# A change to a kernel

A Trainium2 kernel in Tile for eight cores. Each change is traced through the code before it is run; then its result is given, and at the end why.

## The inputs

From the reference program:

~~~python
kernel_name = 'mk_adj_resnorm_d1_adj_r2_1f7e69'
_drawn_inputs = setup_float32
def setup_float32(seed: int=0):
    np.random.seed(seed)
    _w = jnp.asarray
    def _rec_inputs():
        import jax
        import jax.numpy as jnp
        _gk = jax.random.key(0)
        x = -0.0001071 + 1.001 * jax.random.normal(jax.random.fold_in(_gk, 1), (8, 1500, 64), jnp.float32)
        _w = (1.0 + jnp.arange(1500, dtype=jnp.float32)) ** (-0.5)
        _w = _w / _w.mean()
        _pij = jnp.clip(0.0106667 * _w[:, None] * _w[None, :], 0.0, 1.0)
        _a = jax.random.uniform(jax.random.fold_in(_gk, 2), (8, 1500, 1500)) < _pij
        _af = _a.astype(jnp.float32)
        adj = _af
        return (x, adj)
    x, adj = _rec_inputs()
    def _L0_gnn_setup():
        import jax, jax.numpy as jnp
        import numpy as np
        B, N, F = (2, 1500, 64)
        H, OUT, ATT = (4, 16, 16)
        DENSITY = 0.01
        key = jax.random.key(0)
        ks = jax.random.split(key, 6)
        h = jax.random.normal(ks[0], (B, N, F), dtype=jnp.float32)
        a = (jax.random.uniform(ks[1], (B, N, N)) < DENSITY).astype(jnp.float32)
        glorot = lambda k, shape: jax.random.uniform(k, shape, jnp.float32, -1.0, 1.0) * jnp.sqrt(6.0 / (shape[-2] + shape[-1]))
        kernel = glorot(ks[2], (H, F, OUT))
        attention_kernel = glorot(ks[3], (H, F, ATT))
        attention_kernel_2 = glorot(ks[4], (H, F, ATT))
        bias = jax.random.normal(ks[5], (1, 1, H, OUT), dtype=jnp.float32) * 0.01
        return {'h': h, 'a': a, 'kernel': kernel, 'attention_kernel': attention_kernel, 'attention_kernel_2': attention_kernel_2, 'bias': bias}
    _L0_gnn_all = _L0_gnn_setup()
    _L0_gnn_in = {k: v for k, v in _L0_gnn_all.items() if k in ('kernel', 'attention_kernel', 'attention_kernel_2', 'bias')}
    del _L0_gnn_all
    return {'x': x, 'adj': adj, 'L0_gnn_kernel': _L0_gnn_in['kernel'], 'L0_gnn_attention_kernel': _L0_gnn_in['attention_kernel'], 'L0_gnn_attention_kernel_2': _L0_gnn_in['attention_kernel_2'], 'L0_gnn_bias': _L0_gnn_in['bias']}
def setup_float32(seed=0):
    import zlib
    import numpy as np
    out = dict(_drawn_inputs(seed))
    spreads = {}
    factors = {'L0_gnn_bias': 7.56}
    for name, (base, spread) in spreads.items():
        noise = np.random.default_rng([zlib.crc32(name.encode()), seed]).standard_normal(out[name].shape)
        drawn = base * np.exp(spread * noise) if base else spread * noise
        out[name] = jnp.asarray(drawn.astype(out[name].dtype))
    for name, factor in factors.items():
        out[name] = (out[name] * factor).astype(out[name].dtype)
    return out
def setup_inputs():
    return {k: jnp.asarray(v).astype(jnp.bfloat16) for k, v in setup_float32(0).items()}
~~~

## The kernel

This version passes the check below.

~~~python
import concourse.bass as bass
import concourse.tile as tile
from concourse import mybir
F32 = mybir.dt.float32
BF16 = mybir.dt.bfloat16
ACTF = mybir.ActivationFunctionType
OP = mybir.AluOpType
AX = mybir.AxisListType
N = 1500
NT = 12
CH = [(0, 512), (512, 512), (1024, 476)]
PSC = 2.0 ** -11
SHIFT = 25.6
def input_shard_spec():
    b = ("core_a", "core_b", "hbm")
    return {"x": (b, None, None), "adj": (b, None, None)}
def kernel(tc, ins, outs):
    nc = tc.nc
    x, adj = ins["x"], ins["adj"]
    kern, k1, k2, bias = (ins["L0_gnn_kernel"], ins["L0_gnn_attention_kernel"],
                          ins["L0_gnn_attention_kernel_2"], ins["L0_gnn_bias"])
    out = outs[0]
    ms = [min(128 * t, N - 128) for t in range(NT)]
    with (
        tc.sbuf_pool(name="const", bufs=1) as cp,
        tc.sbuf_pool(name="work", bufs=3) as wp,
        tc.sbuf_pool(name="fin", bufs=2) as fp,
        tc.psum_pool(name="zp", bufs=3) as zp,
        tc.psum_pool(name="ap", bufs=1) as ap_,
        tc.psum_pool(name="mp", bufs=1) as mp,
    ):
        xn = cp.tile([128, 3, 4, 64], BF16, name="xn")
        nc.vector.memset(xn[:, 2], 0.0)
        for c, (n0, w) in enumerate(CH):
            nc.scalar.dma_start(out=xn[0:w // 4, c], in_=x[0, n0:n0 + w, :].rearrange("(p j) f -> p j f", j=4))
        ws = cp.tile([65, 4, 32], BF16, name="ws")
        wo = cp.tile([65, 4, 32], BF16, name="wo")
        wf = cp.tile([65, 4, 32], BF16, name="wf")
        for t_, src, cval in ((ws, k1, -8704.0), (wo, k2, 1.0), (wf, kern, 1.0)):
            nc.gpsimd.memset(t_[:], 0.0)
            nc.scalar.dma_start(out=t_[0:64, :, 0:16], in_=src[:, :, :].rearrange("h f d -> f h d"))
            nc.gpsimd.memset(t_[64:65, :, 16:17], cval)
        bb = cp.tile([128, 64], BF16, name="bb")
        nc.scalar.dma_start(out=bb[:], in_=bias[0].rearrange("o h d -> o (h d)").to_broadcast((128, 64)) if False else bias[0, :, :, :].rearrange("o h d -> o (h d)").broadcast_to((128, 64)))
        at = cp.tile([128, NT, 1504], BF16, name="at")
        atx = cp.tile([128, NT, 16], BF16, name="atx")
        for (n0, n1) in ((0, 512), (512, 1024), (1024, 1488)):
            for b0, b1 in ((0, 4), (4, 8), (8, 11)):
                nc.sync.dma_start_transpose(out=at[:, b0:b1, n0:n1], in_=adj[0, n0:n1, 128 * b0:128 * b1])
            nc.sync.dma_start_transpose(out=at[:, 11:12, n0:n1], in_=adj[0, n0:n1, N - 128:N])
        nc.sync.dma_start_transpose(out=atx[:, 0:11, :], in_=adj[0, N - 16:N, 0:1408])
        nc.sync.dma_start_transpose(out=atx[:, 11:12, :], in_=adj[0, N - 16:N, N - 128:N])
        nc.gpsimd.tensor_copy(at[:, :, 1488:1500], atx[:, :, 4:16])
        idb = cp.tile([128, 128], BF16, name="idb")
        nc.gpsimd.memset(idb[:], 0.0)
        nc.gpsimd.affine_select(out=idb[:], in_=idb[:], compare_op=OP.not_equal, fill=1.0, base=0,
                                pattern=[[-1, 128]], channel_multiplier=1)
        idf = cp.tile([128, 128], F32, name="idf")
        nc.gpsimd.tensor_copy(idf[:], idb[:])
        nshift = cp.tile([128, 1], F32, name="nshift")
        nc.vector.memset(nshift[:], 0.2 / PSC)
        mhalf = cp.tile([128, 4], F32, name="mhalf")
        nc.vector.memset(mhalf[:], -0.5)
        xT = cp.tile([65, N], BF16, name="xT")
        nc.gpsimd.memset(xT[64:65, :], 1.0)
        fs1 = cp.tile([128, N], BF16, name="fs1")
        fs2 = cp.tile([128, N], BF16, name="fs2")
        fo = cp.tile([128, N], BF16, name="fo")
        ft = cp.tile([128, NT, 4, 32], BF16, name="ft")
        for c, (n0, w) in enumerate(CH):
            pt = mp.tile([64, 4, 128], BF16, name="pt", tag="m")
            for j in range(4):
                nc.tensor.transpose(pt[:, j, :], xn[:, c, j, :], idb[:])
            nc.vector.tensor_copy(xT[0:64, n0:n0 + w].rearrange("f (p j) -> f j p", j=4), pt[:, :, 0:w // 4])
        for c, (n0, w) in enumerate(CH):
            pp = zp.tile([128, 2, 512], F32, name="pp", tag="z")
            nc.tensor.matmul(pp[:, 0, 0:w], lhsT=ws[:].rearrange("f h d -> f (h d)"), rhs=xT[:, n0:n0 + w], start=True, stop=True)
            nc.tensor.matmul(pp[:, 1, 0:w], lhsT=wo[:].rearrange("f h d -> f (h d)"), rhs=xT[:, n0:n0 + w], start=True, stop=True)
            nc.scalar.mul(fs1[:, n0:n0 + w], pp[:, 0, 0:w], PSC)
            nc.vector.tensor_copy(fo[:, n0:n0 + w], pp[:, 1, 0:w])
            nc.scalar.mul(fs2[:, n0:n0 + w], pp[:, 0, 0:w], PSC * 0.25)
        for g in range(3):
            pf = zp.tile([128, 4, 4, 32], F32, name="pf", tag="z")
            for k in range(4):
                t = 4 * g + k
                nc.tensor.matmul(pf[:, k].rearrange("p h d -> p (h d)"), lhsT=xT[:, ms[t]:ms[t] + 128],
                                 rhs=wf[:].rearrange("f h d -> f (h d)"), start=True, stop=True)
            nc.vector.tensor_copy(ft[:, 4 * g:4 * g + 4], pf[:])
        nc.vector.memset(ft[0:36, 11], 0.0)
        res = cp.tile([128, 3, 4, 64], BF16, name="res")
        nc.vector.memset(res[:, 2], 0.0)
        u = 0
        for c, (n0, w) in enumerate(CH):
            agg = ap_.tile([128, 512], F32, name="agg", tag="agg")
            for t in range(NT):
                for p in range(2):
                    z = zp.tile([128, 2, 512], F32, name="z", tag="z")
                    for i in range(2):
                        h = 2 * p + i
                        nc.tensor.matmul(z[:, i, 0:w], lhsT=fo[32 * h:32 * h + 16, ms[t]:ms[t] + 128],
                                         rhs=fs1[32 * h:32 * h + 16, n0:n0 + w], start=True, stop=True)
                    wt = wp.tile([128, 2, 512], BF16, name="wt", tag="wt", bufs=4)
                    am = at[:, t:t + 1, n0:n0 + w].to_broadcast((128, 2, w)) if False else at[:, t:t + 1, n0:n0 + w].broadcast_to((128, 2, w))
                    onact = u % 8 == 7
                    if onact:
                        nc.scalar.activation(z[:, :, 0:w], z[:, :, 0:w], ACTF.Relu)
                    else:
                        nc.vector.scalar_tensor_tensor(z[:, :, 0:w], z[:, :, 0:w], 0.0, am, OP.max, OP.add)
                    for i in range(2):
                        h = 2 * p + i
                        nc.tensor.matmul(z[:, i, 0:w], lhsT=fo[32 * h:32 * h + 17, ms[t]:ms[t] + 128],
                                         rhs=fs2[32 * h:32 * h + 17, n0:n0 + w], start=False, stop=True,
                                         skip_group_check=True)
                    if onact:
                        w0 = wp.tile([128, 2, 512], BF16, name="w0", tag="w0", bufs=2)
                        nc.scalar.activation(w0[:, :, 0:w], z[:, :, 0:w], ACTF.Exp, scale=0.2 / PSC, bias=nshift[:])
                        nc.gpsimd.tensor_tensor(wt[:, :, 0:w], w0[:, :, 0:w], am, OP.mult)
                    else:
                        nc.scalar.activation(wt[:, :, 0:w], z[:, :, 0:w], ACTF.Exp, scale=0.2 / PSC)
                    for i in range(2):
                        h = 2 * p + i
                        nc.tensor.matmul(agg[32 * h:32 * h + 32, 0:w], lhsT=ft[:, t, h, :], rhs=wt[:, i, 0:w],
                                         start=(t == 0), stop=(t == NT - 1), skip_group_check=True)
                    u += 1
            np_ = w // 4
            asb = fp.tile([128, 512], F32, name="asb")
            nc.vector.tensor_copy(asb[:, 0:w], agg[:, 0:w])
            T = mp.tile([128, 4, 4, 32], F32, name="T", tag="m")
            for j in range(4):
                nc.tensor.transpose(T[0:np_, j].rearrange("p h d -> p (h d)"),
                                    asb[:, 0:w].rearrange("q (p j) -> q j p", j=4)[:, j, :], idf[:])
            rc = fp.tile([128, 4, 4, 1], F32, name="rc")
            nc.vector.tensor_scalar_max(rc[0:np_], T[0:np_, :, :, 16:17], 1e-30)
            nc.vector.reciprocal(rc[0:np_], rc[0:np_])
            y = fp.tile([128, 4, 64], F32, name="y")
            yv = y[:].rearrange("p j (h d) -> p j h d", h=4)
            nc.vector.tensor_tensor(yv[0:np_], T[0:np_, :, :, 0:16], rc[0:np_].broadcast_to((np_, 4, 4, 16)), OP.mult)
            bbv = bb[0:np_].rearrange("p (o d) -> p o d", o=1).broadcast_to((np_, 4, 64))
            nc.vector.tensor_tensor(y[0:np_], y[0:np_], bbv, OP.add)
            nc.vector.scalar_tensor_tensor(y[0:np_], y[0:np_], 0.0, xn[0:np_, c], OP.max, OP.add)
            st = fp.tile([128, 4], F32, name="st")
            nc.vector.reduce_sum(st[0:np_], y[0:np_], axis=AX.X)
            nc.vector.tensor_scalar_mul(st[0:np_], st[0:np_], 1.0 / 64)
            sv = lambda a: a[0:np_].rearrange("p (j o) -> p j o", o=1).broadcast_to((np_, 4, 64))
            nc.vector.tensor_tensor(y[0:np_], y[0:np_], sv(st), OP.subtract)
            sq = fp.tile([128, 4, 64], F32, name="sq")
            nc.vector.tensor_tensor(sq[0:np_], y[0:np_], y[0:np_], OP.mult)
            vr = fp.tile([128, 4], F32, name="vr")
            nc.vector.reduce_sum(vr[0:np_], sq[0:np_], axis=AX.X)
            nc.vector.tensor_scalar(vr[0:np_], vr[0:np_], 1.0 / 64, 1e-5, OP.mult, OP.add)
            rs = fp.tile([128, 4], F32, name="rs")
            nc.gpsimd.tensor_tensor(rs[0:np_], vr[0:np_], mhalf[0:np_], OP.pow)
            nc.vector.tensor_tensor(res[0:np_, c], y[0:np_], sv(rs), OP.mult)
        every = cp.tile([128, 8, 768], BF16, name="every")
        with tc.collective(replica_groups=[list(range(8))], shared_outs=[every[:]], sems=1) as cc:
            (recv,) = cc.sems
            inc = cc.remote_dma_broadcast_einops(every[:], res[:].rearrange("p c j d -> p (c j d)"), remote_sem=recv, repeat="R p f -> S p R f")
            cc.wait_inc(recv, inc, acquire=[every[:]])
        for c, (n0, w) in enumerate(CH):
            for b in range(8):
                eng = nc.sync if b % 2 else nc.scalar
                eng.dma_start(out=out[b, n0:n0 + w, :].rearrange("(p j) d -> p j d", j=4),
                              in_=every[0:w // 4, b, 256 * c:256 * c + 256].rearrange("p (j d) -> p j d", j=4))
~~~

## The check

Each version is built for the chip and then run in the instruction-level simulator with its race detector on. The run must end, and the outputs must be finite and agree with the reference within bounds. A version can fail by a data race, a semaphore race, a deadlock, NaN or inf, wrong values, a read of memory that it has not written, or a refusal by the build. The simulator fills memory that was never written with NaN and refuses most reads of bytes that still belong to an earlier tile. Tile gives a tile its slot at its first write; tiles of one tag take their slots in the order in which the code first writes them, while other ready work may be reordered; a deadlock over slots is found when the kernel is built.

## Change 1, to the kernel above

~~~diff
--- before.py
+++ after.py
@@ -6,158 +6,341 @@
 ACTF = mybir.ActivationFunctionType
 OP = mybir.AluOpType
 AX = mybir.AxisListType
+ET = mybir.EngineType
 N = 1500
 NT = 12
 CH = [(0, 512), (512, 512), (1024, 476)]
+MS = [min(128 * t, N - 128) for t in range(NT)]
 PSC = 2.0 ** -11
-SHIFT = 25.6
+ESC = 0.2 / PSC
 def input_shard_spec():
     b = ("core_a", "core_b", "hbm")
     return {"x": (b, None, None), "adj": (b, None, None)}
+def _units():
+    pats = {
+        0: [2, 2, "ft0", 2, 2, "fo1", 2, 2, "ft1", 2, 2, "fo2", 2, 2, "ft2", 2, 2, 2, "fs1", 2, 2, 2, "fs2",
+            2, 2, 2, 1, 2, 2, 2, 1, 2, 2],
+        1: [1, 2, 2, 2, 1, 2, 2, 2, "T0", 2, 2, 2, 1, 2, 2, 2, 1, 2, 2, 2, 1, 2, 2, 2, 1, 2, 2, 2, 1],
+        2: [2, 2, 2, 1, 2, 2, 2, "T1", 2, 2, 2, 1, 2, 2, 2, 1, 2, 2, 2, 1, 2, 2, 2, 1, 2, 2, 1],
+    }
+    units = []
+    for c in range(3):
+        heads = [(t, h) for t in range(NT) for h in range(4)]
+        for it in pats[c]:
+            if isinstance(it, int):
+                take, heads = heads[:it], heads[it:]
+                if take:
+                    units.append(("H", c, take))
+            elif it[0] == "T":
+                units.append(("T", int(it[1])))
+            else:
+                units.append(("P", it[:2], int(it[2])))
+        while heads:
+            take, heads = heads[:2], heads[2:]
+            units.append(("H", c, take))
+    return units
 def kernel(tc, ins, outs):
     nc = tc.nc
     x, adj = ins["x"], ins["adj"]
     kern, k1, k2, bias = (ins["L0_gnn_kernel"], ins["L0_gnn_attention_kernel"],
                           ins["L0_gnn_attention_kernel_2"], ins["L0_gnn_bias"])
     out = outs[0]
-    ms = [min(128 * t, N - 128) for t in range(NT)]
     with (
         tc.sbuf_pool(name="const", bufs=1) as cp,
         tc.sbuf_pool(name="work", bufs=3) as wp,
         tc.sbuf_pool(name="fin", bufs=2) as fp,
-        tc.psum_pool(name="zp", bufs=3) as zp,
+        tc.psum_pool(name="z2", bufs=3) as z2p,
+        tc.psum_pool(name="z1", bufs=1) as z1p,
         tc.psum_pool(name="ap", bufs=1) as ap_,
-        tc.psum_pool(name="mp", bufs=1) as mp,
+        tc.manual_schedule(engines={ET.PE, ET.Activation, ET.DVE}),
     ):
         xn = cp.tile([128, 3, 4, 64], BF16, name="xn")
-        nc.vector.memset(xn[:, 2], 0.0)
-        for c, (n0, w) in enumerate(CH):
-            nc.scalar.dma_start(out=xn[0:w // 4, c], in_=x[0, n0:n0 + w, :].rearrange("(p j) f -> p j f", j=4))
         ws = cp.tile([65, 4, 32], BF16, name="ws")
         wo = cp.tile([65, 4, 32], BF16, name="wo")
         wf = cp.tile([65, 4, 32], BF16, name="wf")
-        for t_, src, cval in ((ws, k1, -8704.0), (wo, k2, 1.0), (wf, kern, 1.0)):
-            nc.gpsimd.memset(t_[:], 0.0)
-            nc.scalar.dma_start(out=t_[0:64, :, 0:16], in_=src[:, :, :].rearrange("h f d -> f h d"))
-            nc.gpsimd.memset(t_[64:65, :, 16:17], cval)
-        bb = cp.tile([128, 64], BF16, name="bb")
-        nc.scalar.dma_start(out=bb[:], in_=bias[0].rearrange("o h d -> o (h d)").to_broadcast((128, 64)) if False else bias[0, :, :, :].rearrange("o h d -> o (h d)").broadcast_to((128, 64)))
+        nc.vector.memset(ws[:], 0.0)
+        nc.vector.memset(wo[:], 0.0)
+        nc.vector.memset(wf[:], 0.0)
+        nc.vector.memset(xn[:, 2], 0.0)
+        def loadx(eng, c):
+            n0, w = CH[c]
+            eng.dma_start(out=xn[0:w // 4, c], in_=x[0, n0:n0 + w, :].rearrange("(p j) f -> p j f", j=4))
+        loadx(nc.sync, 0)
+        nc.scalar.dma_start(out=ws[0:64, :, 0:16], in_=k1[:, :, :].rearrange("h f d -> f h d"))
+        nc.sync.dma_start(out=wo[0:64, :, 0:16], in_=k2[:, :, :].rearrange("h f d -> f h d"))
+        loadx(nc.scalar, 1)
+        loadx(nc.sync, 2)
+        nc.scalar.dma_start(out=wf[0:64, :, 0:16], in_=kern[:, :, :].rearrange("h f d -> f h d"))
+        nc.scalar.dma_start(out=wf[64:65, :, 0:16], in_=bias[0, :, :, :])
         at = cp.tile([128, NT, 1504], BF16, name="at")
         atx = cp.tile([128, NT, 16], BF16, name="atx")
-        for (n0, n1) in ((0, 512), (512, 1024), (1024, 1488)):
-            for b0, b1 in ((0, 4), (4, 8), (8, 11)):
+        first = [(0, 1), (1, 4), (4, 8), (8, 11)]
+        rest = [(0, 4), (4, 8), (8, 11)]
+        for ci, (n0, n1) in enumerate(((0, 512), (512, 1024), (1024, 1488))):
+            for b0, b1 in (first if ci == 0 else rest):
                 nc.sync.dma_start_transpose(out=at[:, b0:b1, n0:n1], in_=adj[0, n0:n1, 128 * b0:128 * b1])
             nc.sync.dma_start_transpose(out=at[:, 11:12, n0:n1], in_=adj[0, n0:n1, N - 128:N])
         nc.sync.dma_start_transpose(out=atx[:, 0:11, :], in_=adj[0, N - 16:N, 0:1408])
         nc.sync.dma_start_transpose(out=atx[:, 11:12, :], in_=adj[0, N - 16:N, N - 128:N])
-        nc.gpsimd.tensor_copy(at[:, :, 1488:1500], atx[:, :, 4:16])
+        warm = cp.tile([128, 512], BF16, name="warm")
+        nc.vector.memset(warm[:], 0.0)
         idb = cp.tile([128, 128], BF16, name="idb")
         nc.gpsimd.memset(idb[:], 0.0)
         nc.gpsimd.affine_select(out=idb[:], in_=idb[:], compare_op=OP.not_equal, fill=1.0, base=0,
                                 pattern=[[-1, 128]], channel_multiplier=1)
-        idf = cp.tile([128, 128], F32, name="idf")
-        nc.gpsimd.tensor_copy(idf[:], idb[:])
-        nshift = cp.tile([128, 1], F32, name="nshift")
-        nc.vector.memset(nshift[:], 0.2 / PSC)
-        mhalf = cp.tile([128, 4], F32, name="mhalf")
-        nc.vector.memset(mhalf[:], -0.5)
-        xT = cp.tile([65, N], BF16, name="xT")
-        nc.gpsimd.memset(xT[64:65, :], 1.0)
-        fs1 = cp.tile([128, N], BF16, name="fs1")
-        fs2 = cp.tile([128, N], BF16, name="fs2")
-        fo = cp.tile([128, N], BF16, name="fo")
-        ft = cp.tile([128, NT, 4, 32], BF16, name="ft")
-        for c, (n0, w) in enumerate(CH):
-            pt = mp.tile([64, 4, 128], BF16, name="pt", tag="m")
-            for j in range(4):
-                nc.tensor.transpose(pt[:, j, :], xn[:, c, j, :], idb[:])
-            nc.vector.tensor_copy(xT[0:64, n0:n0 + w].rearrange("f (p j) -> f j p", j=4), pt[:, :, 0:w // 4])
-        for c, (n0, w) in enumerate(CH):
-            pp = zp.tile([128, 2, 512], F32, name="pp", tag="z")
-            nc.tensor.matmul(pp[:, 0, 0:w], lhsT=ws[:].rearrange("f h d -> f (h d)"), rhs=xT[:, n0:n0 + w], start=True, stop=True)
-            nc.tensor.matmul(pp[:, 1, 0:w], lhsT=wo[:].rearrange("f h d -> f (h d)"), rhs=xT[:, n0:n0 + w], start=True, stop=True)
-            nc.scalar.mul(fs1[:, n0:n0 + w], pp[:, 0, 0:w], PSC)
-            nc.vector.tensor_copy(fo[:, n0:n0 + w], pp[:, 1, 0:w])
-            nc.scalar.mul(fs2[:, n0:n0 + w], pp[:, 0, 0:w], PSC * 0.25)
-        for g in range(3):
-            pf = zp.tile([128, 4, 4, 32], F32, name="pf", tag="z")
-            for k in range(4):
-                t = 4 * g + k
-                nc.tensor.matmul(pf[:, k].rearrange("p h d -> p (h d)"), lhsT=xT[:, ms[t]:ms[t] + 128],
-                                 rhs=wf[:].rearrange("f h d -> f (h d)"), start=True, stop=True)
-            nc.vector.tensor_copy(ft[:, 4 * g:4 * g + 4], pf[:])
-        nc.vector.memset(ft[0:36, 11], 0.0)
-        res = cp.tile([128, 3, 4, 64], BF16, name="res")
-        nc.vector.memset(res[:, 2], 0.0)
-        u = 0
-        for c, (n0, w) in enumerate(CH):
-            agg = ap_.tile([128, 512], F32, name="agg", tag="agg")
-            for t in range(NT):
-                for p in range(2):
-                    z = zp.tile([128, 2, 512], F32, name="z", tag="z")
-                    for i in range(2):
-                        h = 2 * p + i
-                        nc.tensor.matmul(z[:, i, 0:w], lhsT=fo[32 * h:32 * h + 16, ms[t]:ms[t] + 128],
-                                         rhs=fs1[32 * h:32 * h + 16, n0:n0 + w], start=True, stop=True)
-                    wt = wp.tile([128, 2, 512], BF16, name="wt", tag="wt", bufs=4)
-                    am = at[:, t:t + 1, n0:n0 + w].to_broadcast((128, 2, w)) if False else at[:, t:t + 1, n0:n0 + w].broadcast_to((128, 2, w))
-                    onact = u % 8 == 7
-                    if onact:
-                        nc.scalar.activation(z[:, :, 0:w], z[:, :, 0:w], ACTF.Relu)
+        cc4 = cp.tile([128, 4], F32, name="cc4")
+        nc.gpsimd.memset(cc4[:], 0.0)
+        nc.gpsimd.affine_select(out=cc4[:], in_=cc4[:], compare_op=OP.not_equal, fill=-1.0625, base=-16,
+                                pattern=[[-32, 4]], channel_multiplier=1)
+        nc.gpsimd.tensor_copy(at[:, :, 1488:1500], atx[:, :, 4:16])
+        ccol = cp.tile([128, 1], F32, name="ccol")
+        nc.vector.reduce_sum(ccol[:], cc4[:], axis=AX.X)
+        eshift = cp.tile([128, 1], F32, name="eshift")
+        nc.vector.memset(eshift[:], ESC)
+        epsc = cp.tile([128, 1], F32, name="epsc")
+        nc.vector.memset(epsc[:], 1e-5)
+        nc.vector.memset(wo[64:65, :, 16:17], 1.0)
+        nc.vector.memset(wf[64:65, :, 16:17], 1.0)
+        xT = [cp.tile([65, 512], BF16, name=f"xT{c}") for c in range(3)]
+        for c in range(3):
+            nc.vector.memset(xT[c][64:65, :], 1.0)
+        tb = cp.tile([65, 128], BF16, name="tb")
+        fs1 = [cp.tile([128, 512], BF16, name=f"fs1{c}") for c in range(3)]
+        fs2 = [cp.tile([128, 512], BF16, name=f"fs2{c}") for c in range(3)]
+        fo = [cp.tile([128, 512], BF16, name=f"fo{c}") for c in range(3)]
+        ft = [cp.tile([128, 4, 4, 32], BF16, name=f"ft{c}") for c in range(3)]
+        res = [cp.tile([128, 4, 64], BF16, name=f"res{c}") for c in range(3)]
+        nc.gpsimd.memset(res[2][:], 0.0)
+        tl = fp.tile([128, 1], F32, name="tl")
+        nc.scalar.activation(tl[:], eshift[:], ACTF.Ln)
+        nc.scalar.activation(tl[:], tl[:], ACTF.Exp, scale=-1.0)
+        def flat(wt_):
+            return wt_[:].rearrange("f h d -> f (h d)")
+        wz = z2p.tile([128, 2, 512], F32, name="wz", tag="z2")
+        for i in range(6):
+            nc.tensor.matmul(wz[:, i % 2, :], lhsT=warm[:, 0:128], rhs=warm[:], start=True, stop=True)
+        pt = z2p.tile([64, 3, 4, 128], BF16, name="pt", tag="z2")
+        for c in range(3):
+            for j in range(4):
+                nc.tensor.transpose(pt[:, c, j, :], xn[:, c, j, :], idb[:])
+        def evx(eng, c, j0, j1):
+            w4 = CH[c][1] // 4
+            o = xT[c][0:64, 0:4 * w4].rearrange("f (p j) -> f j p", j=4)[:, j0:j1]
+            i = pt[:, c, j0:j1, 0:w4]
+            eng(o, i)
+        evx(nc.vector.tensor_copy, 0, 0, 2)
+        evx(nc.scalar.copy, 0, 2, 4)
+        evx(nc.scalar.copy, 1, 0, 4)
+        evx(nc.vector.tensor_copy, 2, 0, 4)
+        nc.vector.tensor_scalar_mul(tb[64:65, :], wf[64:65].rearrange("f h d -> f (h d)"), 1e-30)
+        def proj(dst, w_, c):
+            w = CH[c][1]
+            nc.tensor.matmul(dst[:, 0:w], lhsT=flat(w_), rhs=xT[c][:, 0:w], start=True, stop=True)
+        def mkfs2(c):
+            w = CH[c][1]
+            nc.gpsimd.tensor_scalar(fs2[c][:, 0:w], fs1[c][:, 0:w], 0.25, ccol[:], OP.mult, OP.add)
+        pp = z2p.tile([128, 2, 512], F32, name="pp", tag="z2")
+        proj(pp[:, 0], ws, 0)
+        proj(pp[:, 1], wo, 0)
+        nc.scalar.mul(fs1[0][:], pp[:, 0, :], PSC)
+        nc.vector.tensor_copy(fo[0][:], pp[:, 1, :])
+        mkfs2(0)
+        units = _units()
+        U = len(units)
+        s1 = [k for k, u in enumerate(units) if u[0] == "H" and len(u[2]) == 1]
+        onact = set(s1)
+        st = [dict() for _ in units]
+        agg = [None] * 3
+        asb = [None] * 3
+        pending = []
+        def mslice(t):
+            if t < 11:
+                return t // 4, 128 * (t % 4)
+            return 2, MS[11] - 1024
+        def emit_S(k):
+            u = units[k]
+            if u[0] == "H":
+                _, c, hs = u
+                w = CH[c][1]
+                z = (z2p if len(hs) == 2 else z1p).tile([128, len(hs), 512], F32, name="z", tag=f"z{len(hs)}")
+                st[k]["z"] = z
+                for i, (t, h) in enumerate(hs):
+                    fc, o = mslice(t)
+                    nc.tensor.matmul(z[:, i, 0:w], lhsT=fo[fc][32 * h:32 * h + 32, o:o + 128],
+                                     rhs=fs1[c][32 * h:32 * h + 32, 0:w], start=True, stop=True)
+            elif u[0] == "P":
+                z = z1p.tile([128, 512], F32, name="pz", tag="z1")
+                st[k]["z"] = z
+                if u[1] == "ft":
+                    g = u[2]
+                    for q in range(4):
+                        fc, o = mslice(4 * g + q)
+                        nc.tensor.matmul(z[:, 128 * q:128 * q + 128], lhsT=xT[fc][:, o:o + 128], rhs=flat(wf),
+                                         start=True, stop=True)
+                else:
+                    proj(z, wo if u[1] == "fo" else ws, u[2])
+            else:
+                c = u[1]
+                T = z1p.tile([128, 4, 4, 32], BF16, name="T", tag="z1")
+                st[k]["z"] = T
+                transT(c, T)
+        def transT(c, T):
+            n0, w = CH[c]
+            for j in range(4):
+                nc.tensor.transpose(T[0:w // 4, j].rearrange("p h d -> p (h d)"),
+                                    asb[c][:, 0:w].rearrange("q (p j) -> q j p", j=4)[:, j, :], idb[:])
+        def amask(k):
+            _, c, hs = units[k]
+            n0, w = CH[c]
+            t0, t1 = hs[0][0], hs[-1][0]
+            a = at[:, t0:t1 + 1, n0:n0 + w]
+            if len(hs) == 2 and t0 == t1:
+                a = a.broadcast_to((128, 2, w))
+            return a
+        def emit_relu(k):
+            _, c, hs = units[k]
+            w = CH[c][1]
+            z = st[k]["z"]
+            if k in onact:
+                nc.scalar.activation(z[:, :, 0:w], z[:, :, 0:w], ACTF.Relu)
+            else:
+                nc.vector.scalar_tensor_tensor(z[:, :, 0:w], z[:, :, 0:w], 0.0, amask(k), OP.max, OP.add)
+        def emit_S2(k):
+            _, c, hs = units[k]
+            w = CH[c][1]
+            z = st[k]["z"]
+            for i, (t, h) in enumerate(hs):
+                fc, o = mslice(t)
+                nc.tensor.matmul(z[:, i, 0:w], lhsT=fo[fc][32 * h:32 * h + 32, o:o + 128],
+                                 rhs=fs2[c][32 * h:32 * h + 32, 0:w], start=False, stop=True, skip_group_check=True)
+        def emit_exp(k):
+            _, c, hs = units[k]
+            w = CH[c][1]
+            z = st[k]["z"]
+            L = len(hs)
+            wt = wp.tile([128, L, 512], BF16, name="wt", tag=f"wt{L}", bufs=8 if L == 2 else 4)
+            if k in onact:
+                w0 = wp.tile([128, L, 512], BF16, name="w0", tag="w0", bufs=2)
+                nc.scalar.activation(w0[:, :, 0:w], z[:, :, 0:w], ACTF.Exp, scale=ESC, bias=eshift[:])
+                nc.gpsimd.tensor_tensor(wt[:, :, 0:w], w0[:, :, 0:w], amask(k), OP.mult)
+            else:
+                nc.scalar.activation(wt[:, :, 0:w], z[:, :, 0:w], ACTF.Exp, scale=ESC)
+            st[k]["wt"] = wt
+            for i, (t, h) in enumerate(hs):
+                pending.append((k, c, t, h, wt[:, i, 0:w]))
+        def emit_G(item):
+            k, c, t, h, wv = item
+            w = CH[c][1]
+            if agg[c] is None:
+                agg[c] = ap_.tile([128, 512], F32, name="agg", tag="agg")
+                nc.tensor.matmul(agg[c][:, 0:w], lhsT=tb[64:65, :], rhs=xT[c][64:65, 0:w], start=True, stop=False,
+                                 skip_group_check=True)
+            if t == 11:
+                lhsT = ft[2][:, 3, h, :]
+            else:
+                lhsT = ft[t // 4][:, t % 4, h, :]
+            nc.tensor.matmul(agg[c][32 * h:32 * h + 32, 0:w], lhsT=lhsT, rhs=wv, start=False,
+                             stop=(t == NT - 1), skip_group_check=True)
+        def emit_asb(c):
+            w = CH[c][1]
+            asb[c] = fp.tile([128, 512], BF16, name="asb")
+            if c == 2:
+                hw = w // 2
+                nc.vector.tensor_copy(asb[c][:, 0:hw], agg[c][:, 0:hw])
+                nc.scalar.copy(asb[c][:, hw:w], agg[c][:, hw:w])
+            else:
+                nc.vector.tensor_copy(asb[c][:, 0:w], agg[c][:, 0:w])
+        def finalize(c, T):
+            P = CH[c][1] // 4
+            rc = fp.tile([128, 16, 1], F32, name="rc")
+            Tm = T[0:P].rearrange("p j h d -> p (j h) d")
+            nc.vector.reciprocal(rc[0:P], Tm[:, :, 16:17])
+            y = fp.tile([128, 4, 64], F32, name="y")
+            yv = y[0:P].rearrange("p j (h d) -> p (j h) d", h=4)
+            nc.vector.scalar_tensor_tensor(yv, Tm[:, :, 0:16], 0.0, rc[0:P].broadcast_to((P, 16, 16)), OP.max, OP.mult)
+            nc.vector.tensor_tensor(y[0:P], y[0:P], xn[0:P, c], OP.add)
+            bs = fp.tile([128, 4, 6], F32, name="bs")
+            mv = fp.tile([128, 4, 2], F32, name="mv")
+            for j in range(4):
+                nc.vector.bn_stats(bs[0:P, j], y[0:P, j])
+            for j in range(4):
+                nc.vector.bn_aggr(mv[0:P, j], bs[0:P, j])
+            rs = fp.tile([128, 4, 1], F32, name="rs")
+            nc.scalar.activation(rs[0:P], mv[0:P, :, 1:2], ACTF.Ln, bias=epsc[0:P])
+            nc.scalar.activation(rs[0:P], rs[0:P], ACTF.Exp, scale=-0.5)
+            for j in range(4):
+                nc.vector.tensor_scalar(res[c][0:P, j], y[0:P, j], mv[0:P, j, 0:1], rs[0:P, j], OP.subtract, OP.mult)
+        every = [cp.tile([128, 8, 256], BF16, name=f"every{c}") for c in range(3)]
+        def exchange(c):
+            n0, w = CH[c]
+            with tc.collective(replica_groups=[list(range(8))], shared_outs=[every[c][:]], sems=1) as cc:
+                (recv,) = cc.sems
+                inc = cc.remote_dma_broadcast_einops(every[c][:], res[c][:].rearrange("p j d -> p (j d)"),
+                                                     remote_sem=recv, repeat="R p f -> S p R f")
+                cc.wait_inc(recv, inc, acquire=[every[c][:]])
+            nc.sync.dma_start(out=out[:, n0:n0 + w, :].rearrange("b (p j) d -> p b (j d)", j=4),
+                              in_=every[c][0:w // 4])
+        last = {c: max(k for k, u in enumerate(units) if u[0] == "H" and u[1] == c) for c in range(3)}
+        flushed = -1
+        LEAD = 3
+        for k in range(LEAD):
+            emit_S(k)
+        if 0 in onact:
+            emit_relu(0)
+        for k in range(U + 6):
+            kind = units[k][0] if k < U else None
+            if kind == "H":
+                if k not in onact:
+                    emit_relu(k)
+            for c in range(3):
+                if flushed >= c and asb[c] is None and k >= last[c] + 4:
+                    emit_asb(c)
+            if kind == "H":
+                emit_S2(k)
+            if k + 1 < U and units[k + 1][0] == "H" and k + 1 in onact:
+                emit_relu(k + 1)
+            if kind == "H":
+                emit_exp(k)
+            elif kind == "P":
+                _, what, c = units[k]
+                z = st[k]["z"]
+                if what == "ft":
+                    nc.vector.tensor_copy(ft[c][:].rearrange("p t h d -> p (t h d)"), z[:])
+                    if c == 2:
+                        nc.vector.memset(ft[2][0:36, 3], 0.0)
+                else:
+                    w = CH[c][1]
+                    if what == "fo":
+                        nc.scalar.copy(fo[c][:, 0:w], z[:, 0:w])
                     else:
-                        nc.vector.scalar_tensor_tensor(z[:, :, 0:w], z[:, :, 0:w], 0.0, am, OP.max, OP.add)
-                    for i in range(2):
-                        h = 2 * p + i
-                        nc.tensor.matmul(z[:, i, 0:w], lhsT=fo[32 * h:32 * h + 17, ms[t]:ms[t] + 128],
-                                         rhs=fs2[32 * h:32 * h + 17, n0:n0 + w], start=False, stop=True,
-                                         skip_group_check=True)
-                    if onact:
-                        w0 = wp.tile([128, 2, 512], BF16, name="w0", tag="w0", bufs=2)
-                        nc.scalar.activation(w0[:, :, 0:w], z[:, :, 0:w], ACTF.Exp, scale=0.2 / PSC, bias=nshift[:])
-                        nc.gpsimd.tensor_tensor(wt[:, :, 0:w], w0[:, :, 0:w], am, OP.mult)
-                    else:
-                        nc.scalar.activation(wt[:, :, 0:w], z[:, :, 0:w], ACTF.Exp, scale=0.2 / PSC)
-                    for i in range(2):
-                        h = 2 * p + i
-                        nc.tensor.matmul(agg[32 * h:32 * h + 32, 0:w], lhsT=ft[:, t, h, :], rhs=wt[:, i, 0:w],
-                                         start=(t == 0), stop=(t == NT - 1), skip_group_check=True)
-                    u += 1
-            np_ = w // 4
-            asb = fp.tile([128, 512], F32, name="asb")
-            nc.vector.tensor_copy(asb[:, 0:w], agg[:, 0:w])
-            T = mp.tile([128, 4, 4, 32], F32, name="T", tag="m")
-            for j in range(4):
-                nc.tensor.transpose(T[0:np_, j].rearrange("p h d -> p (h d)"),
-                                    asb[:, 0:w].rearrange("q (p j) -> q j p", j=4)[:, j, :], idf[:])
-            rc = fp.tile([128, 4, 4, 1], F32, name="rc")
-            nc.vector.tensor_scalar_max(rc[0:np_], T[0:np_, :, :, 16:17], 1e-30)
-            nc.vector.reciprocal(rc[0:np_], rc[0:np_])
-            y = fp.tile([128, 4, 64], F32, name="y")
-            yv = y[:].rearrange("p j (h d) -> p j h d", h=4)
-            nc.vector.tensor_tensor(yv[0:np_], T[0:np_, :, :, 0:16], rc[0:np_].broadcast_to((np_, 4, 4, 16)), OP.mult)
-            bbv = bb[0:np_].rearrange("p (o d) -> p o d", o=1).broadcast_to((np_, 4, 64))
-            nc.vector.tensor_tensor(y[0:np_], y[0:np_], bbv, OP.add)
-            nc.vector.scalar_tensor_tensor(y[0:np_], y[0:np_], 0.0, xn[0:np_, c], OP.max, OP.add)
-            st = fp.tile([128, 4], F32, name="st")
-            nc.vector.reduce_sum(st[0:np_], y[0:np_], axis=AX.X)
-            nc.vector.tensor_scalar_mul(st[0:np_], st[0:np_], 1.0 / 64)
-            sv = lambda a: a[0:np_].rearrange("p (j o) -> p j o", o=1).broadcast_to((np_, 4, 64))
-            nc.vector.tensor_tensor(y[0:np_], y[0:np_], sv(st), OP.subtract)
-            sq = fp.tile([128, 4, 64], F32, name="sq")
-            nc.vector.tensor_tensor(sq[0:np_], y[0:np_], y[0:np_], OP.mult)
-            vr = fp.tile([128, 4], F32, name="vr")
-            nc.vector.reduce_sum(vr[0:np_], sq[0:np_], axis=AX.X)
-            nc.vector.tensor_scalar(vr[0:np_], vr[0:np_], 1.0 / 64, 1e-5, OP.mult, OP.add)
-            rs = fp.tile([128, 4], F32, name="rs")
-            nc.gpsimd.tensor_tensor(rs[0:np_], vr[0:np_], mhalf[0:np_], OP.pow)
-            nc.vector.tensor_tensor(res[0:np_, c], y[0:np_], sv(rs), OP.mult)
-        every = cp.tile([128, 8, 768], BF16, name="every")
-        with tc.collective(replica_groups=[list(range(8))], shared_outs=[every[:]], sems=1) as cc:
-            (recv,) = cc.sems
-            inc = cc.remote_dma_broadcast_einops(every[:], res[:].rearrange("p c j d -> p (c j d)"), remote_sem=recv, repeat="R p f -> S p R f")
-            cc.wait_inc(recv, inc, acquire=[every[:]])
-        for c, (n0, w) in enumerate(CH):
-            for b in range(8):
-                eng = nc.sync if b % 2 else nc.scalar
-                eng.dma_start(out=out[b, n0:n0 + w, :].rearrange("(p j) d -> p j d", j=4),
-                              in_=every[0:w // 4, b, 256 * c:256 * c + 256].rearrange("p (j d) -> p j d", j=4))
+                        nc.scalar.mul(fs1[c][:, 0:w], z[:, 0:w], PSC)
+                        mkfs2(c)
+            elif kind == "T":
+                finalize(units[k][1], st[k]["z"])
+                exchange(units[k][1])
+            if k + LEAD < U:
+                emit_S(k + LEAD)
+            def ready(it):
+                lag = 3 if it[0] in onact else 2
+                c = it[1]
+                return it[0] + lag <= k and (c == 0 or asb[c - 1] is not None)
+            while pending and ready(pending[0]):
+                c = pending[0][1]
+                n = 0
+                while n < 4 and n < len(pending) and ready(pending[n]) and pending[n][1] == c:
+                    n += 1
+                if n < 4 and not (k >= last[c] + 3):
+                    break
+                for it in pending[:n]:
+                    emit_G(it)
+                del pending[:n]
+                if not any(it[1] == c for it in pending) and k >= last[c]:
+                    flushed = c
+        while pending:
+            emit_G(pending.pop(0))
+        if asb[2] is None:
+            emit_asb(2)
+        T = z1p.tile([128, 4, 4, 32], BF16, name="T", tag="z1")
+        transT(2, T)
+        finalize(2, T)
+        exchange(2)
~~~

### Trace

1. The diff in order.
 - Header: adds `ET`, `MS`, `ESC`, and `_units()`, a per-chunk list of work units.
 - Pools: PSUM becomes `z2` (bufs 3), `z1` (bufs 1) and `ap` (bufs 1), and `tc.manual_schedule(engines={ET.PE, ET.Activation, ET.DVE})` is entered.
 - Loads: weight memsets move to Vector, bias goes into row 64 of `wf`, and the first transpose group is split.
 - Constants: `cc4`, `ccol`, `eshift`, `epsc`, `warm` and `tb` appear; `idf`, `nshift`, `mhalf` and `bb` go.
 - Projections: `xT`, `fs1`, `fs2`, `fo`, `ft` and `res` become one tile per chunk; chunk 0's `fs1`, `fs2` and `fo` are projected up front, the rest inside units.
 - Main loop: software pipeline with `LEAD = 3`, `emit_S`, relu, `emit_S2`, exp, and a delayed `emit_G` queue.
 - Final stage: bf16 `asb` and `T`, `bn_stats`, and Ln/Exp for the inverse root.
 - Exchange: three collectives, one per chunk.

2. PSUM space. A `z2` tile is 2 x 512 x 4 = 4096 bytes, two banks, times 3 = 6. `z1` is 2048 bytes, one bank, and `agg` is one. The total is 8 banks, exactly full. `pt` is 3 x 4 x 128 x 2 = 3072 bytes, within two banks; each 256-byte transpose stays inside one bank. `T` is 4 x 4 x 32 x 2 = 1024 bytes. The space fits.

3. Constants. Is the removed -8704 row replaced? Old: -8704 x 2^-11 x 0.25 = -1.0625 in row 16 of each head in `fs2`. New: `cc4` gets -1.0625 where p - 16 - 32i = 0, `ccol` sums it, and `mkfs2` adds it per partition. `fs1` row 16 is zero because `ws` is zero there, so K=32 contractions add nothing new in the first pass. In the second, `fo` row 16 is 1 from `wo[64:65, :, 16:17]`. The ACT branch has no mask added, and its bias `ESC` supplies the missing 1. The values agree.

4. Bias and denominator. `wf` row 64 holds the bias in columns 0:16 and 1.0 in column 16, so each `ft` row carries feature + bias, and division by the sum of weights leaves the bias whole. `tb` times the ones row seeds 1e-30 of the same row with `start=True` over all 128 output partitions, so the later `start=False` matmuls add, as the Trainium skill's PSUM page says for set bits. An empty row gives bias, not 0/0. `scalar_tensor_tensor(max 0, mult rc)` is relu then division with a positive denominator. This is sound.

5. First writers of moved names. `fo[1]` is first needed at t = 4, head 16. Eight two-head units precede it (indices 0, 1, 3, 4, 6, 7, 9, 10), so the user is unit 12, whose S is emitted in iteration 9; the `fo1` copy is in iteration 5. `ft[0]` is copied in iteration 2, and the first G comes from unit 0 at k = 2, after that copy. Each is written before its reader.

6. Slots of `z2` under the fixed order. `wz`, `pt` and `pp` use three slots and are all consumed before `emit_S(0)`. Later, `emit_S(k + 3)` is emitted after unit k's S2 and exp, so at most units k+1, k+2 and k+3 are open: three. This closes.

7. Slots of `z1`, bufs = 1. The same argument leaves one slot only if any two `z1` units are at least 3 apart: `emit_S(m)` is issued in iteration m-3, and the previous user must be finished by then. Are they always? Chunk 0's pattern by index: 0, 1 twos; 2 `ft0`; 3, 4; 5 `fo1`; 6, 7; 8 `ft1`; 9, 10; 11 `fo2`; 12, 13; 14 `ft2`; 15-17; 18 `fs1`; 19-21; 22 `fs2`; 23-25; 26 single; 27-29; 30 single; 31, 32 twos. Gaps of 3 and 4 are fine up to 30.

8. The end of chunk 0. There are 12 x 4 = 48 heads. Twos through index 29 number 10 + 3 + 3 + 3 + 3 = 22, giving 44 heads; with singles 26 and 30, 46. Index 31 takes the last two: 48. Index 32 finds `heads` empty, and `if take:` drops it. So chunk 0 yields units 0..31, and chunk 1, whose pattern begins with `1`, puts its first single at unit 32. Singles sit at 30 and 32: a gap of 2.

9. Run those iterations.
 - k = 27: `emit_S(30)` writes a `z1` tile.
 - k = 29: relu and S2 for unit 29, `emit_relu(30)` on ACT, exp(29), then `emit_S(32)`, whose first write needs the single `z1` slot.
 - k = 30: `emit_S2(30)` on PE, then `emit_exp(30)` on ACT, the last reader of unit 30's tile.
 The slot is released only after exp(30). Exp(30) reads what S2(30) writes. S2(30) stands behind S(32) in the PE program.

10. Could PE run S2(30) first? For an ordinary schedule, ready work might be moved ahead. Here `manual_schedule` names PE, Activation and DVE, so the written order binds PE. The Trainium skill's TensorE page also says MATMULs start and complete in program order, so the chip cannot break the knot. The cycle is S(32) -> release of z(30) -> exp(30) -> S2(30) -> S(32).

11. Remaining places. Chunk 1 has 21 twos and 6 singles before its final `1` finds no heads, so units 32..59; singles and T0 are 4 apart. `last[0]` = 31, `asb[0]` is emitted by k = 35, and transT(0) is emitted in iteration 37. Chunk 2 starts at 60, T1 is unit 67 with S in iteration 64, and `asb[1]` comes at 63. Its singles at indices 23 and 26 are exactly 3 apart, which works. The gap of 2 occurs only at units 30 and 32.

12. Forecast. Arithmetic, space and first writes hold. The fault met first is the `z1` slot cycle, certain if the manual order is kept and found when the kernel is built: a deadlock is expected.

Verdict before the run: it deadlocks (chance of passing: 12 in 100).

### Result

The version deadlocked.

~~~text
concourse.bass_interp.DeadlockException: Deadlock detected!
Tile z_488 (needed by I-489, InstMatmult from kernel.py::169) is waiting for a slot of tag 'z1' of pool 'z1' (bufs=1); all of that tag's slots are held by z_472.
If the tiles on a line above must be live at the same time, raise bufs= for their tag or give some of them another tag.
Core 0, ins I-490, InstMatmult from kernel.py::242 deadlocked waiting for instruction I-489, InstMatmult from kernel.py::169 to start in instruction I-490
Core 0, ins I-491, InstMatmult from kernel.py::242 deadlocked waiting for instruction I-490, InstMatmult from kernel.py::242 to start in instruction I-491
Core 0, ins I-492, InstMatmult from kernel.py::242 deadlocked waiting for instruction I-490, InstMatmult from kernel.py::242 to start in instruction I-492
Core 0, ins I-494, InstMatmult from kernel.py::214 deadlocked waiting for instruction I-493, InstMatmult from kernel.py::242 to start in instruction I-494
Core 0, ins I-497, InstActivation from kernel.py::224 deadlocked waiting for instruction I-494, InstMatmult from kernel.py::214 to complete in instruction I-497
Core 0, ins I-498, InstTensorTensor from kernel.py::225 deadlocked waiting for instruction I-497, InstActivation from concourse/kern
~~~

## Trying a fix

Steps 8 to 10 found this: `z_488` is likely unit 32's tile and `z_472` unit 30's. I-489 is its S matmul, I-490 to I-493 include the G matmuls, I-494 is `emit_S2(30)` and I-497 its Exp. Consecutive `z1` units must stand three apart.

~~~diff
--- before.py
+++ after.py
@@ -21,5 +21,5 @@
         0: [2, 2, "ft0", 2, 2, "fo1", 2, 2, "ft1", 2, 2, "fo2", 2, 2, "ft2", 2, 2, 2, "fs1", 2, 2, 2, "fs2",
             2, 2, 2, 1, 2, 2, 2, 1, 2, 2],
-        1: [1, 2, 2, 2, 1, 2, 2, 2, "T0", 2, 2, 2, 1, 2, 2, 2, 1, 2, 2, 2, 1, 2, 2, 2, 1, 2, 2, 2, 1],
+        1: [2, 1, 2, 2, 1, 2, 2, 2, "T0", 2, 2, 2, 1, 2, 2, 2, 1, 2, 2, 2, 1, 2, 2, 2, 1, 2, 2, 2, 1],
         2: [2, 2, 2, 1, 2, 2, 2, "T1", 2, 2, 2, 1, 2, 2, 2, 1, 2, 2, 2, 1, 2, 2, 2, 1, 2, 2, 1],
     }
~~~

The single moves from unit 32 to 33, so `z1` users are 30, 33, 36 and 40. `emit_S(33)` now follows `emit_exp(30)`, and `emit_S(36)` follows `emit_exp(33)`. Chunk 1 still has 21 pairs and 6 singles, its later indices are unchanged, and PSUM stays at 8 banks. `z2` holds at most three open units. The remaining risk is what the deadlock hid: bf16 `asb` accuracy or a race in the three exchanges. Neither looks likely. Chance of passing: 85 in 100.

The patched version passed the check.

The run confirms that the slot wait is gone and that the hidden risks in the forecast did not fail the check; the patched version was not run on a chip. The patch cures the fault for the check by moving one single, and keeps the pipeline, `LEAD = 3` and the pool sizes. "Consecutive `z1` units must stand three apart" means at least three: 36 and 40 stand four apart. It is needed after a head unit, whose exp waits for a second-pass matmul; after a projection unit, whose copy waits for no later matmul of its own, a shorter distance need not deadlock. No other printed place needs mending.

## Why change 1 failed

`z1p` has `bufs=1`, and `emit_S(k + LEAD)` comes after `emit_exp(k)` in one iteration, so `z1` units at least `LEAD` indices apart never wait on a reader written later. The rule comes from the code and the message. Before the change, the loop wrote each tile's first matmul, second matmul and exp in that order before it opened the next tile, so a slot's earlier readers always stood ahead of its next writer.

On a chip. The build stops while the instructions are being ordered, so no program exists and nothing reaches a chip.

The trace in hindsight. Steps 7 to 10 decided it: the distance rule between head units, the dropped `2` and the indices 30 and 32 follow from the code, and the message shows the cycle through the second-pass matmul and exp. Only the "only if" of step 7 is too strict, since it also covers projection units.

Step 5 is false in "the first G comes from unit 0 at k = 2". At k = 2 only unit 0's two items are ready, so `n < 4` breaks the loop; the first G comes at k = 3. The copy of `ft[0]` in iteration 2 still precedes it.

Step 10 took the binding of PE order from the name `manual_schedule`, whose code is not printed. The message's chain of "to start" waits supports it. The trace named no second fault, and the patched version showed none.

To carry over. When a hand-ordered software pipeline writes a tile LEAD units early, after the last access to the current unit's tile, list the real unit indices, dropped entries and chunk joins included, and check that every two users of a tag with one slot are at least LEAD apart. Where they are closer, check that no reader or writer of the earlier tile stands, or depends on work that stands, behind the later tile's first write on an engine held to the written order.
